# A change to a kernel

A Trainium2 kernel in raw Bass. Each change is traced through the code before it is run; then its result is given, and at the end why.

## The inputs

From the reference program:

~~~python
kernel_name = 'mk_decoder_postln_d4_seqx_r8_3918d8'
~~~

The reference program's inputs, by name, type and shape:

~~~text
x: float32 [8, 128, 256]
ctx_2048: float32 [8, 128, 256]
mask_BxS2_bk0: bool [8, 128]
L0_attn_w_qkv: float32 [3072, 256]
L0_attn_w_proj: float32 [256, 2048]
L0_xattn_Wq: float32 [512, 256]
L0_xattn_Wk: float32 [256, 64]
L0_xattn_Wv: float32 [256, 64]
L0_xattn_Wsk: float32 [256, 64]
L0_xattn_Wsv: float32 [256, 64]
L0_xattn_Wo: float32 [256, 256]
L0_ffn_weight: float32 [256, 256]
L0_ffn_lora_A: float32 [8, 16, 256]
L0_ffn_lora_B: float32 [8, 256, 16]
L0_ffn_router_w: float32 [8, 256]
L1_attn_Wq: float32 [256, 2048]
L1_attn_Wk: float32 [256, 2048]
L1_attn_Wv: float32 [256, 2048]
L1_attn_Wo: float32 [2048, 256]
L1_attn_lambda_init: float32 [16]
L1_xattn_gamma: float32 []
L1_ffn_gate_w: float32 [32, 256]
L1_ffn_Wg: float32 [32, 256, 96]
L1_ffn_Wu: float32 [32, 256, 96]
L1_ffn_Wd: float32 [32, 96, 256]
L1_ffn_cWg: float32 [16, 256, 128]
L1_ffn_cWu: float32 [16, 256, 128]
L1_ffn_cWd: float32 [16, 128, 256]
L2_attn_Wq: float32 [256, 256]
L2_attn_bq: float32 [256]
L2_attn_Wk: float32 [256, 256]
L2_attn_bk: float32 [256]
L2_attn_Wv: float32 [256, 256]
L2_attn_bv: float32 [256]
L2_attn_Wo: float32 [256, 256]
L2_attn_bo: float32 [256]
L2_xattn_w: float32 [256]
L2_xattn_u: float32 [256]
L2_ffn_Wg: float32 [16, 256]
L2_ffn_W1: float32 [16, 176, 256]
L2_ffn_W2: float32 [16, 256, 176]
L2_ffn_W3: float32 [16, 176, 256]
L2_ffn_W1s: float32 [352, 256]
L2_ffn_W2s: float32 [256, 352]
L2_ffn_W3s: float32 [352, 256]
L3_attn_in_proj_w: float32 [256, 1024]
L3_attn_conv_w: float32 [512, 1, 4]
L3_attn_conv_b: float32 [512]
L3_attn_x_proj_w: float32 [512, 160]
L3_attn_dt_proj_w: float32 [128, 512]
L3_attn_dt_proj_b: float32 [512]
L3_attn_out_proj_w: float32 [512, 256]
L3_attn_A_log: float32 [512, 16]
L3_attn_D_param: float32 [512]
L3_ffn_gate_w: float32 [8, 256]
L3_ffn_w1: float32 [8, 128, 256]
L3_ffn_w2: float32 [8, 256, 128]
L3_ffn_w3: float32 [8, 128, 256]
L3_ffn_sw1: float32 [128, 256]
L3_ffn_sw2: float32 [256, 128]
L3_ffn_sw3: float32 [128, 256]
~~~

## The kernel

This version passes the check below. Parts that the changes do not touch are left out, as marked.

~~~python
from collections import namedtuple
from contextlib import ExitStack
import numpy as np
import concourse.bass as bass
from concourse import mybir
F32 = mybir.dt.float32
F32R = mybir.dt.float32r
BF16 = mybir.dt.bfloat16
U16 = mybir.dt.uint16
U8 = mybir.dt.uint8
ALU = mybir.AluOpType
ACT = mybir.ActivationFunctionType
# ... lines 13 to 25 left out
CF = {}
CFN = 0
for _n, _w in (("id", 128), ("bm16", 8), ("cos", 128), ("sin", 128), ("lowq", 1), ("lowk", 1)):
    CF[_n] = (CFN, CFN + _w)
# ... lines 30 to 38 left out
def constants():
    p = np.arange(128)
    cf = np.zeros((128, CFN), np.float32)
    cf[:, CF["id"][0]:CF["id"][1]] = np.eye(128)
    cf[:, CF["bm16"][0]:CF["bm16"][1]] = 0.25 * (p[:, None] // 16 == np.arange(8)[None, :])
    d = p % 16
    j = (d % 8).astype(np.float32)
    theta = np.float32(10000.0) ** (np.float32(-2.0) * j / np.float32(16))
# ... lines 47 to 54 stand in the diff
    cb[:, CB["m0"][0]:CB["m0"][1]] = np.tile(m0, (1, 4))
    mc = np.where(p[:, None] >= p[None, :], 0.0, NEG)
    cb[:, CB["mc"][0]:CB["mc"][1]] = np.tile(mc, (1, 4))
# ... lines 58 to 61 left out
    for jb, segs in enumerate(WIN):
        for src, k0, n, col in segs:
            rel = (k0 + np.arange(n))[None, :] - (32 * jb + q)[:, None]
            ok = (rel <= 0) & (-rel < (64 if src else 32))
# ... lines 66 to 93 left out
        self.sem, self.base = sem, base
    def at(self, n):
        return self.sem, (self.base + n if n > 0 else 0)
class Engine:
    def __init__(self, e, sem):
        self.e, self.sem, self.n, self.seen = e, sem, 0, {}
    def wait_ge(self, sem, value):
        if value > self.seen.get(sem, 0):
            self.seen[sem] = value
            self.e.wait_ge(sem, value)
# ... lines 104 to 108 left out
    def mm(self, o, l, r, start, stop):
        return self.e.matmul(o, l, r, start=start, stop=stop, skip_group_check=True)
# ... lines 111 to 118 left out
    def st3(self, o, a, s, b, op0, op1):
        return self.e.scalar_tensor_tensor(out=o, in0=a, scalar=s, in1=b, op0=op0, op1=op1)
# ... lines 121 to 124 left out
def build(nc, A, out):
    with ExitStack() as ctx:
        def sb(name, shape, dt=F32):
            return ctx.enter_context(nc.sbuf_tensor(name, shape, dt))
        def sem(name):
            return ctx.enter_context(nc.semaphore(name))
        X = sb("X", [128, 8, 256])
        Y = sb("Y", [128, 8, 256])
        XT = sb("XT", [128, 2, 1024])
        CX = sb("CX", [128, 8, 256])
        CT = sb("CT", [128, 2, 1024])
        sm = sb("sm", [128, SMN])
        cf = sb("cf", [128, CFN])
# ... lines 138 to 152 left out
        banks = [ctx.enter_context(nc.psum_tensor(f"ps{i}", [128, 512], F32))[:, :] for i in range(8)]
# ... lines 154 to 170 left out
        def stage(**counts):
            made = {}
            for name, n in counts.items():
                if name not in sems:
                    sems[name], sent[name] = sem("s_" + name), 0
                made[name] = Signal(sems[name], sent[name])
                sent[name] += n
            return namedtuple("Stage", made)(**made)
# ... lines 179 to 191 stand in the diff
            return cf[:, CF[n][0]:CF[n][1]]
        def cbc(n):
            return cb[:, CB[n][0]:CB[n][1]]
        ident = cfc("id")
# ... lines 196 to 205 left out
        def four(i):
            return slice(512 * i, 512 * (i + 1))
        def tok(b):
            return slice(128 * b, 128 * (b + 1))
# ... lines 210 to 217 left out
        def loaded(k):
            return s_w[k % 3], 16 * (k // 3 + 1)
        Ends = namedtuple("Ends", "added aggr rstd normed xturned xt")
        N = {}
# ... lines 222 to 226 left out
        def need_xt(e, l, b):
            if l == 0:
                e.wait_ge(s_x, 16)
            else:
                e.wait_ge(*N[l - 1].xt.at(b + 1))
        def need_x(e, l, b):
            if l == 0:
                e.wait_ge(s_n, 16)
            else:
                e.wait_ge(*N[l - 1].normed.at(b + 1))
        def need_room(e, l):
            if l > 0:
                e.wait_ge(*N[l - 1].added.at(8))
        def dve_add(e, l, b, src, base=None, scalar=None):
            y = Y[:, b, :]
            need_x(e, l, b)
            if scalar is None:
                e.tt(y, src, X[:, b, :] if base is None else base, ALU.add).then_inc(N[l].added.sem, 1)
            else:
                e.st3(y, src, scalar, X[:, b, :], ALU.mult, ALU.add).then_inc(N[l].added.sem, 1)
            e.wait_ge(*N[l].added.at(b + 1))
            e.e.bn_stats(stt[:, b, :], y).then_inc(e.sem, e.up())
            e.settle()
            e.e.bn_aggr(mv[:, b, :], stt[:, b, :]).then_inc(N[l].aggr.sem, 1)
        def pool_rstd(e, l, b):
            e.wait_ge(*N[l].aggr.at(b + 1))
            e.ts(rs[:, b:b + 1], mv[:, b, 1:2], 1e-5, ALU.add).then_inc(e.sem, e.up())
            e.settle()
            e.tt(rs[:, b:b + 1], rs[:, b:b + 1], half[:, b:b + 1], ALU.pow).then_inc(N[l].rstd.sem, 1)
        def dve_norm(e, l, b):
            e.wait_ge(*N[l].rstd.at(b + 1))
            e.ts(X[:, b, :], Y[:, b, :], mv[:, b, 0:1], ALU.subtract, rs[:, b:b + 1], ALU.mult).then_inc(N[l].normed.sem, 1)
        def state_bank(l):
            return banks[7][:, 0:256]
        def need_state_bank(e, l, b):
            if b:
                e.wait_ge(*N[l].xt.at(b))
            elif l > 0 and l != 7:
                e.wait_ge(*N[l - 1].xt.at(8))
        def pe_turn_state(e, l, b):
            e.wait_ge(*N[l].normed.at(b + 1))
            need_state_bank(e, l, b)
            tp(e, state_bank(l)[:, 0:128], X[:, b, 0:128])
            tp(e, state_bank(l)[:, 128:256], X[:, b, 128:256]).then_inc(N[l].xturned.sem, 1)
        def act_copy_state(e, l, b):
            e.wait_ge(*N[l].xturned.at(b + 1))
            e.e.copy(XT[:, :, tok(b)], state_bank(l).rearrange("p (c n) -> p c n", c=2)).then_inc(N[l].xt.sem, 1)
        class Halves:
# ... lines 275 to 278 left out
            def act(self, e):
                need_room(e, self.l)
                for b in range(8):
                    need_xt(e, self.l, b)
                    e.e.copy(self.hi[:, :, tok(b)], XT[:, :, tok(b)]).then_inc(self.T.xh.sem, 1)
# ... lines 284 to 289 left out
        def dve_soft(e, bank, E, m, n, w, done):
            s3 = bank[:, 0:n * w].rearrange("p (n w) -> p n w", n=n)
            e3 = E[:, 0:n * w].rearrange("p (n w) -> p n w", n=n)
            e.red(m[:, 0:n], s3, ALU.max).then_inc(e.sem, e.up())
            e.settle()
            e.tt(e3, s3, m[:, 0:n].unsqueeze(2).broadcast_to([128, n, w]), ALU.subtract).then_inc(done.sem, 1)
        def pe_turn(e, E, T, n=4):
# ... lines 297 to 299 left out
        class GroupedAttention:
# ... lines 301 to 370 left out
            def pe_job(self, e, job):
# ... lines 372 to 380 left out
                elif job[0] == "v":
                    _, g, t0 = job
                    e.wait_ge(*loaded(first_chunk[self.l] + g // 2))
# ... lines 384 to 418 left out
            def pe(self, e):
# ... lines 420 to 422 left out
                for i in range(36):
                    if 0 <= i - 4:
                        j = i - 4
                        g, b = divmod(j, 4)
                        if b == 0 and g % 2 == 0:
                            for t0 in (0, 4):
                                e.wait_ge(*self.emptied["v", g, t0])
# ... lines 430 to 449 left out
            def dve_job(self, e, job):
                T, k = self.T, self.bank(job)
                if job[0] == "o":
# ... lines 453 to 460 left out
                    e.tt(Y[:, b, :], k[:, 0:256], X[:, b, :] if g == 0 else Y[:, b, :],
                         ALU.add).then_inc(T.taken_d.sem, 1)
                elif not self.by_act(job):
                    x, g, h, n = job
                    e.wait_ge(*T.worked.at(self.place[job] + 1))
                    to = self.q[g % 2][:, 1024 * h:1024 * (h + 1)] if x == "q" else self.k[g // 2 % 2]
                    e.e.tensor_copy(to[:, four(n)], k).then_inc(T.taken_d.sem, 1)
            def dve(self, e):
# ... lines 469 to 472 left out
                for i in range(36):
                    if 0 <= i - 2 < 32:
# ... lines 475 to 478 left out
                        e.red(r, self.E[j % 4].rearrange("p (h w) -> p h w", h=4), ALU.add).then_inc(e.sem, e.up())
# ... lines 480 to 492 left out
            def act_split(self, e, g):
                T = self.T
                for src, o, part in self.parts(g):
                    e.wait_ge(*loaded(first_chunk[self.l] + g // 2))
                    if g:
                        e.wait_ge(*T.worked.at(self.place[self.products(g - 1)[-1]] + 1))
                    e.e.copy(self.half(self.WH, o, 2 * src.shape[2]), src).then_inc(T.wh.sem, 1)
            def act_job(self, e, job):
# ... lines 501 to 504 left out
                if job[0] == "v":
                    _, g, t0 = job
                    e.e.copy(self.v[g // 2 % 2][:, 128 * t0:128 * (t0 + 4)], k).then_inc(T.taken_a.sem, 1)
                else:
                    x, g, h, n = job
                    to = self.q[g % 2][:, 1024 * h:1024 * (h + 1)]
                    e.e.copy(to[:, four(n)], k).then_inc(T.taken_a.sem, 1)
            def act(self, e):
# ... lines 513 to 517 left out
                for i in range(36):
                    if 0 <= i - 4:
# ... lines 520 to 524 left out
                        src = banks[4 + (2 * j + 1) % 3].rearrange("p (x h s c) -> p x h s c", x=2, h=2, s=8)
                        o3 = self.o[g % 2].rearrange("p (h n) -> p h n", h=2)
                        for h in range(2):
                            to = o3[:, h, :].rearrange("p (s m x c) -> p m x s c", s=8, m=4, x=2)[:, b]
# ... lines 529 to 531 left out
                    if 0 <= i - 3 < 32:
# ... lines 533 to 535 left out
                        e.e.copy(self.P[j % 2], banks[4 + 2 * j % 3]).then_inc(T.copied.sem, 1)
# ... lines 537 to 546 left out
            def pool(self, e):
                T = self.T
                def split(g):
                    for src, o, part in self.parts(g):
                        n = 2 * src.shape[2]
# ... lines 552 to 554 left out
                        e.tt(self.half(self.WL, o, n), src, self.half(self.WH, o, n), ALU.subtract).then_inc(T.wl.sem, 1)
                split(0)
                for i in range(34):
                    if 0 <= i - 2:
# ... lines 559 to 561 left out
                        e.tt(e3, e3, self.r[j % 3].unsqueeze(2).broadcast_to([128, 4, 128]),
                             ALU.mult).then_inc(T.scaled.sem, 1)
                    if i % 4 == 0 and i < 28:
                        split(i // 4 + 1)
# ... lines 566 to 571 stand in the diff
                room = Room((AR0, 11312))
                rounded = Room((R1, 12288))
                self.qt = room.ring(2, 1024)
                self.kt = room.ring(2, 1024)
                self.A, self.B = room.take(2048), room.take(2048)
                self.Y = Y[:, :, :].rearrange("p b n -> p (b n)")
                Qg, Kg = rounded.take(8 * 1024), rounded.take(4 * 1024)
                self.VP = room.ring(2, 8 * 4 * 36)
# ... lines 580 to 582 left out
                self.qt3 = [b.rearrange("p (c n) -> p c n", c=2) for b in self.qt]
                self.kt3 = [b.rearrange("p (c n) -> p c n", c=2) for b in self.kt]
                self.Q4 = Qg.rearrange("p (s k n) -> p s k n", s=2, n=128)
                self.K4 = Kg.rearrange("p (i s n) -> p i s n", i=2, s=2)
                W0 = W[:, self.k0 % 3, :]
                self.E = [W0[:, 2560 + 512 * i:3072 + 512 * i] for i in range(3)]
                self.P = [self.kt[0][:, four(i)] for i in range(2)]
                self.VT = [self.qt[0][:, 128 * i:128 * (i + 1)] for i in range(2)]
                self.OB = [self.qt[0][:, 256 * i:256 * (i + 1)] for i in (1, 2)]
                self.OU = [self.kt[1][:, four(i)] for i in range(2)]
# ... lines 593 to 599 stand in the diff
            def vp(self, b):
                return self.VP[b % 2].rearrange("p (g c j e) -> p g c j e", g=8, c=4, j=4)
            def pe(self, e):
# ... lines 603 to 630 stand in the diff
                        for c in range(2):
# ... lines 632 to 637 stand in the diff
                        j = i - 5
                        b, g = divmod(j, 8)
                        O = banks[(5, 1)[j // 4 % 2]]
# ... lines 641 to 644 left out
                        v4 = self.VP[b % 2].rearrange("p (g c e) -> p g c e", g=8, c=4)
# ... lines 646 to 648 left out
                    if 0 <= i - 3 < 64:
                        j = i - 3
                        e.wait_ge(*T.exped.at(j + 1))
# ... lines 652 to 669 stand in the diff
                            e.wait_ge(*N[l].added.at(b))
                        elif hf == 0:
                            e.wait_ge(*T.vcopied.at(2))
                        elif b < 6:
                            e.wait_ge(*T.vcopied.at(b + 3 if b + 3 <= 8 else 8))
                        e.wait_ge(*T.divided.at(2 * b + hf if hf else 0))
                        e.wait_ge(*T.lifted.at(2 * b + hf + 1))
                        for x in range(4):
                            t = tp(e, work[:, 36 * x:36 * (x + 1)], self.OU[hf][0:36, tok(x)])
                        t.then_inc(T.upright.sem, 1)
                    if t8 == 6 and 1 <= B <= 8:
                        b = B - 1
                        e.wait_ge(*T.divided.at(2 * b + 2))
                        for j in range(4):
                            t = tp(e, work[0:64, tok(j)], self.OB[b % 2][:, 64 * j:64 * (j + 1)])
                        t.then_inc(T.oturned.sem, 1)
                    if t8 == 0 and 2 <= B <= 9:
                        b = B - 2
                        e.wait_ge(*T.ocopied.at(b + 1))
                        for h in range(4):
                            t = e.mm(work[:, 0:256], self.AO[0:64, tok(h)], self.wo[0:64, h, :], h == 0, h == 3)
# ... lines 691 to 693 left out
            def dve(self, e):
                T, l = self.T, self.l
                for x in range(2):
# ... lines 697 to 718 stand in the diff
                    e.wait_ge(*T.valued.at(8 * (b - 1)))
                    for src, r0, n, c, p0, j in VPIECES:
                        t = e.e.tensor_copy(self.vp(b)[p0:p0 + n, :, c, j, 0:8],
                                            self.VT[b % 2][r0:r0 + n, 64 * src:64 * src + 64].rearrange("p (g d) -> p g d", g=8))
                    t.then_inc(T.vplaced.sem, 1)
                parts_k(0)
                parts_q(0, 0, self.B)
                parts_q(0, 1, self.Y)
                for i in range(77):
                    B, t8 = divmod(i, 8)
                    if (t8 == 3 or t8 == 6) and 1 <= B <= 8:
# ... lines 730 to 738 left out
                        for j in range(4):
                            t = e.tt(ob4[:, j], o4[:, :, j, 0:8], rc3[:, :, j].unsqueeze(2).broadcast_to([128, 4, 8]),
# ... lines 741 to 746 left out
                        dve_norm(e, l, B - 2)
                    if i >= 64:
# ... lines 749 to 760 stand in the diff
                    e.wait_ge(*T.scored.at(i + 1))
                    e.wait_ge(*T.turned.at(i - 2))
                    e.wait_ge(s_al, 16)
                    e.st3(E, banks[2 + i % 2], float(1.0 / np.sqrt(np.float32(8))), alibi[:, t8, :], ALU.mult,
                          ALU.add).then_inc(T.biased.sem, 1)
                    e.wait_ge(*T.biased.at(i + 1))
                    e.wait_ge(*T.exped.at(i - 2))
                    e.red(m[:, 0:1], E[:, 0:64], ALU.max, negate=True)
# ... lines 769 to 805 stand in the diff
                        e.wait_ge(*T.oturned.at(b + 1))
                        e.wait_ge(*T.wout.at(b))
                        a4 = self.AO.rearrange("p (h j q) -> p h j q", h=4, j=4)
                        k4 = banks[0][0:64, :].rearrange("p (j h q) -> p j h q", j=4, h=4)
                        for h in range(4):
                            t = e.e.copy(a4[0:64, h], k4[:, :, h, :])
                        t.then_inc(T.ocopied.sem, 1)
                    if 0 <= i - 3 < 64:
# ... lines 814 to 816 left out
                        e.e.copy(self.P[j % 2], banks[(4, 6)[j % 2]]).then_inc(T.copied.sem, 1)
                    if i < 64:
                        if i == 0 or (t8 == 5 and B < 7):
                            b = 0 if i == 0 else B + 1
# ... lines 821 to 832 stand in the diff
                            t = e.act(E[:, c0:c0 + n], E[:, c0:c0 + n], ACT.Exp, bias=m[:, j:j + 1])
                        t.then_inc(T.exped.sem, 1)
                    if t8 == 4 and 2 <= B <= 9:
                        act_copy_state(e, l, B - 2)
# ... lines 837 to 884 stand in the diff
                room = Room((AR0, 11312), (AR2, 5120))
                rounded = Room((R2, 7168))
# ... lines 887 to 895 left out
                self.T = T = stage(xh=8, xs=8, wh=24, wl=24, worked=160, taken_a=64, taken_d=88, scored=64, softed=64,
# ... lines 897 to 942 left out
            def pe_job(self, e, job):
# ... lines 944 to 952 left out
                elif job[0] == "v":
                    _, g, t0 = job
                    e.wait_ge(*T.wl.at(3 * g + 3))
                    e.wait_ge(*T.xs.at(t0 + 2))
# ... lines 957 to 1021 left out
            def dve_job(self, e, job):
                T, k = self.T, self.bank(job)
                if job[0] == "o":
# ... lines 1025 to 1032 left out
                    e.tt(Y[:, b, :], k[:, 0:256], X[:, b, :] if g == 0 else Y[:, b, :],
                         ALU.add).then_inc(T.taken_d.sem, 1)
                elif not self.by_act(job):
                    x, g, h, n = job
                    e.wait_ge(*T.worked.at(self.place[job] + 1))
                    to = (self.q if x == "q" else self.k)[g % 2][:, 1024 * h:1024 * (h + 1)]
                    e.e.tensor_copy(to[:, four(n)], k).then_inc(T.taken_d.sem, 1)
            def dve(self, e):
# ... lines 1041 to 1043 left out
                e.ts(self.lam, self.lam, 1.0, ALU.add).then_inc(e.sem, e.up())
# ... lines 1045 to 1051 left out
                for i in range(70):
# ... lines 1053 to 1056 left out
                    if 0 <= i - 3 < 64:
# ... lines 1058 to 1060 left out
                        e.tt(E[:, 0:256], E[:, 0:256], E[:, 256:512], ALU.add).then_inc(T.joined.sem, 1)
                    if 0 <= i - 2 < 64:
# ... lines 1063 to 1067 left out
                        e.red(r, self.E[j % 5].rearrange("p (h w) -> p h w", h=4), ALU.add).then_inc(e.sem, e.up())
# ... lines 1069 to 1081 left out
            def act_split(self, e, g):
                T = self.T
                for i, src in enumerate(self.parts(g)):
                    e.wait_ge(*loaded(first_chunk[self.l] + g // 2))
                    if g:
                        e.wait_ge(*T.worked.at(self.place[self.products(g - 1)[-1]] + 1))
                    e.e.copy(self.part(self.WH, i), src).then_inc(T.wh.sem, 1)
            def act_job(self, e, job):
# ... lines 1090 to 1093 left out
                if job[0] == "v":
                    _, g, t0 = job
                    e.e.copy(self.v[g % 2][:, 256 * t0:256 * (t0 + 2)], k).then_inc(T.taken_a.sem, 1)
                else:
                    x, g, h, n = job
                    to = (self.q if x == "q" else self.k)[g % 2][:, 1024 * h:1024 * (h + 1)]
                    e.e.copy(to[:, four(n)], k).then_inc(T.taken_a.sem, 1)
            def act(self, e):
# ... lines 1102 to 1108 left out
                for i in range(70):
                    if 0 <= i - 5 < 64:
# ... lines 1111 to 1113 left out
                        e.e.copy(self.o[j % 2], banks[4 + (2 * j + 1) % 3][:, 0:256]).then_inc(T.gathered.sem, 1)
                    if 0 <= i - 4 < 64:
# ... lines 1116 to 1118 left out
                        e.e.copy(self.P[j % 2], banks[4 + 2 * j % 3][:, 0:256]).then_inc(T.copied.sem, 1)
# ... lines 1120 to 1130 left out
            def pool(self, e):
                T = self.T
                def split(g):
                    for i, src in enumerate(self.parts(g)):
# ... lines 1135 to 1137 left out
                        e.tt(self.part(self.WL, i), src, self.part(self.WH, i), ALU.subtract).then_inc(T.wl.sem, 1)
# ... lines 1139 to 1150 left out
        class Routing:
# ... lines 1152 to 1174 left out
            def dve_top(self, e, src):
                E, k = self.E, self.k
                e.e.tensor_copy(self.pad[:, :, 0:E], src).then_inc(e.sem, e.up())
# ... lines 1178 to 1189 left out
            def dve_less_max(self, e, done):
                e.red(self.m, self.lg, ALU.max).then_inc(e.sem, e.up())
                e.settle()
                e.tt(self.ex, self.lg, self.m.unsqueeze(2).broadcast_to([128, 8, self.E]), ALU.subtract).then_inc(done.sem, 1)
# ... lines 1194 to 1196 left out
            def dve_share(self, e, s):
                e.red(s, self.ex, ALU.add).then_inc(e.sem, e.up())
# ... lines 1199 to 1201 left out
                e.tt(self.ex, self.ex, s.unsqueeze(2).broadcast_to([128, 8, self.E]), ALU.mult).then_inc(e.sem, e.up())
# ... lines 1203 to 1206 left out
        class Lora:
# ... lines 1208 to 1218 left out
            def pe(self, e):
                T, l = self.T, self.l
                e.wait_ge(*loaded(first_chunk[l]))
                self.R.pe(e, self.wr, T.logits)
                for i in range(11):
                    b = i - 2
                    if 0 <= b < 8:
# ... lines 1226 to 1229 left out
                        if b >= 2:
                            e.wait_ge(*N[l].added.at(b - 1))
# ... lines 1232 to 1235 left out
                    if i < 8:
# ... lines 1237 to 1239 left out
                        e.mm(k, XT[:, 1, tok(i)], self.wa[:, 1, :], False, True).then_inc(T.ranked.sem, 1)
# ... lines 1241 to 1265 left out
            def act(self, e):
                T, l = self.T, self.l
                self.R.act_exp(e, T.lessmax, T.lexped)
                for i in range(11):
                    if 0 <= i - 2 < 8:
# ... lines 1271 to 1273 left out
                        e.e.copy(self.at[b % 2], banks[3][:, 0:128]).then_inc(T.copied.sem, 1)
# ... lines 1275 to 1279 left out
        class ColumnAttention:
# ... lines 1281 to 1290 left out
            def pe(self, e):
                T, l = self.T, self.l
                need_room(e, l)
                for i in range(71):
# ... lines 1295 to 1314 left out
                    if i < 64:
# ... lines 1316 to 1320 left out
                        e.mm(banks[i % 3], X[:, b, tok(qc)], self.KB[b % 2][:, four(hp)], True, True).then_inc(T.scored.sem, 1)
# ... lines 1322 to 1329 left out
            def dve(self, e):
                T, l = self.T, self.l
                need_room(e, l)
                for i in range(71):
                    b = i // 8 - 1
                    if i % 8 == 4 and i >= 12:
# ... lines 1336 to 1343 left out
                        e.tt(ox.rearrange("p (n d) -> p n d", n=16), o3[:, :, 0:16],
                             rc.unsqueeze(2).broadcast_to([128, 16, 16]), ALU.mult).then_inc(T.divided.sem, 1)
# ... lines 1346 to 1354 left out
            def act(self, e):
                T, l = self.T, self.l
                e.wait_ge(*T.ones.at(1))
                for c in range(2):
                    e.e.copy(self.v4[:, c, :, 0:16], CT[:, c, :].rearrange("p (b d) -> p b d", d=16)).then_inc(T.vplaced.sem, 1)
                for i in range(71):
                    if 0 <= i - 2 < 64:
# ... lines 1362 to 1364 left out
                        e.e.copy(self.P[j % 3], banks[3 + j % 2]).then_inc(T.copied.sem, 1)
# ... lines 1366 to 1370 left out
            def pool(self, e):
# ... lines 1372 to 1374 left out
                for b in range(8):
                    e.wait_ge(s_y, 32)
                    e.wait_ge(*T.scored.at(8 * (b - 1)))
                    e.tt(self.KB[b % 2].rearrange("p (h n) -> p h n", h=8), CX[:, b, :].unsqueeze(1).broadcast_to([128, 8, 256]),
                         cfc("bm16").unsqueeze(2).broadcast_to([128, 8, 256]), ALU.mult).then_inc(T.keyed.sem, 1)
# ... lines 1380 to 1392 left out
        class Experts:
            LAG = 2
            def __init__(self, l, units, free, turn, entries, scaled_in):
# ... lines 1396 to 1403 left out
                c2 = 2 * count
# ... lines 1405 to 1485 left out
            def pe(self, e):
                T, c2 = self.T, 2 * self.count
# ... lines 1488 to 1547 left out
            def dve_run(self, e):
                T, c2 = self.T, 2 * self.count
# ... lines 1550 to 1591 left out
            def act_run(self, e):
                T, c2 = self.T, 2 * self.count
# ... lines 1594 to 1703 left out
        class RotaryAttention:
# ... lines 1705 to 1884 left out
            def pool(self, e):
# ... lines 1886 to 1894 left out
                def keys(m):
                    b, c = divmod(m, 2)
                    e.wait_ge(*T.roped.at(4 * (b // 4) + 4))
                    e.wait_ge(*T.scored.at(2 * m - 6))
                    e.tt(self.KB[m % 4].rearrange("p (h n) -> p h n", h=8),
                         self.k3[:, c, tok(b)].unsqueeze(1).broadcast_to([128, 8, 128]),
                         cfc("bm16").unsqueeze(2).broadcast_to([128, 8, 128]), ALU.mult).then_inc(T.keyed.sem, 1)
# ... lines 1902 to 2032 left out
        class Mamba:
# ... lines 2034 to 2218 left out
            def dve_squares(self, e, b):
                T, rm, sq = self.T, self.rm[b], self.sq[b]
# ... lines 2221 to 2593 left out
        wkv = WeightedKeyValues(7)
# ... lines 2595 to 2597 left out
        at, place = 0, {}
# ... lines 2599 to 2670 left out
def pack(inputs):
    I = {k: np.asarray(v) for k, v in inputs.items()}
# ... lines 2673 to 2677 left out
    if 0 in LAYERS:
        wq, wp = I["L0_attn_w_qkv"], I["L0_attn_w_proj"]
# ... lines 2680 to 2747 left out
    cf, cb, al, sel = constants()
# ... lines 2749 to 2759 left out
def kernel(**inputs):
# ... lines 2761 to 2763 left out
    arrays, A = {}, {}
    for name, a in pack(inputs).items():
        arrays[f"in_{name}"] = a
        A[name] = nc.dram_tensor(f"in_{name}", a.shape, mybir.dt.from_np(a.dtype), kind="ExternalInput").ap()
# ... lines 2768 to 2771 left out
~~~

## The check

Each version is built for the chip and then run in the instruction-level simulator with its race detector on. The run must end, and the outputs must be finite and agree with the reference within bounds. A version can fail by a data race, a semaphore race, a deadlock, NaN or inf, wrong values, a read of memory that it has not written, or a refusal by the build. The simulator fills memory that was never written with NaN and refuses most reads of bytes that still belong to an earlier tile. The race detector takes semaphore waits and drains, with what follows from them, as order. Queue order serves between TensorE's matmuls and transposes, except in the row-tile case below; on another engine it does not order a compute instruction's write after an earlier compute instruction's read, whatever the distance. It also counts as data races, when nothing orders them, two engines on one PSUM bank and 32-partition quadrant, reads included; two matmuls from different row tiles of one tiling mode into one bank and quadrant; and two Pool instructions in which different Q7 cores both read or both write the same 16 partitions, the cores being counted from each operand's start partition. A wait on an engine's compute instruction covers its earlier compute instructions. Most reads of SBUF or PSUM bytes last written under another tensor's name are refused, padding included.

## Change 1, to the kernel above

~~~diff
--- before.py
+++ after.py
@@ -47,8 +47,8 @@
     ang = (np.arange(1, 129, dtype=np.float32)[None, :] * theta[:, None].astype(np.float32)).astype(np.float32)
     cf[:, CF["cos"][0]:CF["cos"][1]] = np.cos(ang)
     cf[:, CF["sin"][0]:CF["sin"][1]] = np.sin(ang) * np.where(d < 8, -1.0, 1.0)[:, None]
-    cf[:, CF["lowq"][0]] = -1.0 * (p % 32 // 8 == 2)
-    cf[:, CF["lowk"][0]] = -1.0 * (p % 32 // 8 == 1)
+    cf[:, CF["lowq"][0]] = -1.0 * (p % 32 % 3 == 2)
+    cf[:, CF["lowk"][0]] = -1.0 * (p % 32 % 3 == 1)
     cb = np.zeros((128, CBN), np.float32)
     cb[:, CB["idb"][0]:CB["idb"][1]] = np.eye(128)
     m0 = np.where(p[:, None] % 16 == p[None, :] % 16, 0.0, NEG)
@@ -179,13 +179,13 @@
         s_own = {n: sem("s_own_" + n) for n in ("pe", "dve", "act", "pool", "sp")}
         s_x, s_c, s_n, s_y, s_al, s_sel, s_m, s_out = (sem("s_" + n) for n in ("x", "c", "n", "y", "al", "sel", "m", "out"))
         s_w = [sem(f"s_w{i}") for i in range(3)]
-        s_q = [sem(f"s_q{i}") for i in range(2)]
-        s_k = [sem(f"s_k{i}") for i in range(2)]
-        s_b = [sem(f"s_b{i}") for i in range(2)]
+        s_q = [sem(f"s_q{i}") for i in range(6)]
+        s_k = [sem(f"s_k{i}") for i in range(3)]
+        s_b = [sem(f"s_b{i}") for i in range(3)]
         s_sh, s_table = [sem(f"s_sh{i}") for i in range(3)], sem("s_table")
-        sq = nc.dram_tensor("sq", (2, 2, 16, 3, 8, 512), F32).ap()
+        sq = nc.dram_tensor("sq", (2, 2, 16, 8, 3, 512), F32).ap()
         shd = nc.dram_tensor("shd", (48, 1024), F32).ap()
-        sk = nc.dram_tensor("sk", (2, 2, 8, 3, 8, 512), F32).ap()
+        sk = nc.dram_tensor("sk", (2, 2, 8, 8, 3, 512), F32).ap()
         def smc(n):
             return sm[:, SM[n][0]:SM[n][1]]
         def cfc(n):
@@ -566,6 +566,7 @@
                 for b in range(8):
                     pool_rstd(e, self.l, b)
         class WindowAttention:
+            PARTS = ((0, 0, 128), (0, 128, 512), (1, 0, 512))
             def __init__(self, l):
                 self.l = l
                 self.k0 = first_chunk[l]
@@ -593,7 +594,7 @@
                 self.wq = W0[:, 0:1024].rearrange("p (c n) -> p c n", c=4)
                 self.wkv = W0[:, 1024:1536].rearrange("p (i c n) -> p i c n", i=4, c=2)
                 self.wo = W0[:, 1536:2560].rearrange("p (h n) -> p h n", h=4)
-                self.T = stage(zeroed=5, padded=2, wproj=8, qcopied=4, kcopied=4, phi=6, plo=6, vproj=8, vcopied=8,
+                self.T = stage(zeroed=2, wproj=12, qcopied=6, kcopied=6, phi=9, plo=9, vproj=8, vcopied=8,
                                vplaced=8, scored=64, biased=64, maxed=64, exped=64, turned=64, copied=64, valued=64,
                                lifted=16, upright=16, divided=16, oturned=8, ocopied=8, wout=8)
                 released[self.k0] = self.T.wout.at(8)
@@ -603,28 +604,45 @@
                 T, l = self.T, self.l
                 work = banks[0]
                 need_room(e, l)
-                for n in range(2):
-                    e.wait_ge(*loaded(self.k0))
-                    e.wait_ge(s_y, 32)
-                    for b in range(4 * n, 4 * n + 4):
+                e.wait_ge(*loaded(self.k0))
+                e.wait_ge(s_y, 32)
+                def queries(p, s, k):
+                    n, t0, t1 = self.PARTS[p]
+                    for c in range(4):
+                        t = e.mm(k[:, 0:t1 - t0], self.wq[:, c, tok(s)],
+                                 (CT if c < 2 else XT)[:, c % 2, 512 * n + t0:512 * n + t1], c == 0, c == 3)
+                    t.then_inc(T.wproj.sem, 1)
+                def keys(p, i, k):
+                    n, t0, t1 = self.PARTS[p]
+                    src = XT if i == 0 else CT
+                    for c in range(2):
+                        t = e.mm(k[0:64, 0:t1 - t0], self.wkv[:, 2 * i, c, :], src[:, c, 512 * n + t0:512 * n + t1], c == 0,
+                                 c == 1)
+                    t.then_inc(T.wproj.sem, 1)
+                for p in range(2):
+                    for b in range(1) if p == 0 else range(1, 4):
                         need_xt(e, l, b)
-                    for c2 in range(2):
-                        e.wait_ge(*T.kcopied.at(2 * n))
-                        e.wait_ge(*T.qcopied.at(2 * n + c2))
-                        for c in range(4):
-                            t = e.mm(work, self.wq[:, c, tok(c2)], (CT if c < 2 else XT)[:, c % 2, four(n)], c == 0, c == 3)
-                        t.then_inc(T.wproj.sem, 1)
+                    for s in range(2):
+                        queries(p, s, banks[4 * p + s])
                     for i in range(2):
-                        e.wait_ge(*T.qcopied.at(2 * n + 2))
-                        e.wait_ge(*T.kcopied.at(2 * n + i))
-                        src = XT if i == 0 else CT
-                        e.mm(work[0:64, :], self.wkv[:, 2 * i, 0, :], src[:, 0, four(n)], True, False)
-                        e.mm(work[0:64, :], self.wkv[:, 2 * i, 1, :], src[:, 1, four(n)], False,
-                             True).then_inc(T.wproj.sem, 1)
+                        keys(p, i, banks[4 * p + 2 + i])
+                def last_part(x):
+                    if x == 0:
+                        e.wait_ge(*T.vcopied.at(1))
+                        for b in range(4, 8):
+                            need_xt(e, l, b)
+                    e.wait_ge(*T.qcopied.at(4 + min(x, 2)))
+                    e.wait_ge(*T.kcopied.at(4 + max(x - 2, 0)))
+                    if x < 2:
+                        queries(2, x, work)
+                    else:
+                        keys(2, x - 2, work)
                 def vals(b):
-                    if b < 2:
-                        e.wait_ge(*T.kcopied.at(4))
-                        e.wait_ge(*T.vcopied.at(b))
+                    if b == 0:
+                        e.wait_ge(*T.qcopied.at(1))
+                    elif b == 1:
+                        e.wait_ge(*T.kcopied.at(6))
+                        e.wait_ge(*T.vcopied.at(1))
                     else:
                         e.wait_ge(*T.divided.at(2 * (b - 2) + 1))
                     for i, src in ((0, XT), (1, CT)):
@@ -632,6 +650,7 @@
                             t = e.mm(work[:, 64 * i:64 * (i + 1)], src[:, c, tok(b)], self.wkv[:, 2 * i + 1, c, :], c == 0,
                                      c == 1)
                     t.then_inc(T.vproj.sem, 1)
+                vals(0)
                 for i in range(77):
                     B, t8 = divmod(i, 8)
                     if 0 <= i - 5 < 64:
@@ -652,18 +671,20 @@
                         e.wait_ge(*T.copied.at(j - 1))
                         pe_turn(e, self.E[j % 3], banks[(4, 6)[j % 2]]).then_inc(T.turned.sem, 1)
                     if i < 64:
-                        if i == 0:
-                            vals(0)
                         if t8 == 5 and B < 7:
                             vals(B + 1)
                         r, s = 32 * (t8 % 4), t8 // 4
                         k = banks[2 + i % 2]
                         e.wait_ge(*T.biased.at(i - 1))
-                        e.wait_ge(*T.plo.at(3 if B < 4 else 6))
+                        e.wait_ge(*T.kcopied.at(4))
+                        e.wait_ge(*T.qcopied.at(4))
+                        e.wait_ge(*T.plo.at(3 if B == 0 else 6 if B < 4 else 9))
                         for j, mems, k0, n, col in SCORES:
                             t = e.mm(k[:, col:col + mems * n], self.Q4[r:r + 24, s, 4 * B + j, :],
                                      self.K4[r:r + 24, 0:mems, s, 128 * B + k0:128 * B + k0 + n], True, True)
                         t.then_inc(T.scored.sem, 1)
+                        if i < 4:
+                            last_part(i)
                     if (t8 == 2 or t8 == 5) and 1 <= B <= 8:
                         b, hf = B - 1, int(t8 == 5)
                         if hf == 0 and b:
@@ -697,22 +718,30 @@
                     e.wait_ge(*T.zeroed.at(x + 1))
                     for _, _, n, c, p0, j in VPIECES:
                         e.e.memset(self.vp(x)[p0:p0 + n, :, c, j, 8:9], 1.0).then_inc(e.sem, e.up())
-                for n in range(2):
+                def copy_keys(p, i):
+                    n, t0, t1 = self.PARTS[p]
+                    k = banks[4 * p + 2 + i] if p < 2 else banks[0]
+                    e.wait_ge(*T.wproj.at(4 * p + 3 + i))
+                    e.e.tensor_copy(self.kt3[n][0:64, 1 - i, t0:t1], k[0:64, 0:t1 - t0]).then_inc(T.kcopied.sem, 1)
+                def parts_k(p):
+                    n, t0, t1 = self.PARTS[p]
+                    s4 = self.A.rearrange("p (i s n) -> p i s n", i=2, s=2)[:, :, :, t0:t1]
+                    to = self.K4[:, :, :, 512 * n + t0:512 * n + t1]
+                    e.wait_ge(*T.phi.at(3 * p + 1))
                     for i in range(2):
-                        e.wait_ge(*T.wproj.at(4 * n + 3 + i))
-                        e.e.tensor_copy(self.kt3[n][0:64, 1 - i, :], banks[0][0:64, :]).then_inc(T.kcopied.sem, 1)
-                def parts_k(n):
-                    s4 = self.A.rearrange("p (i s n) -> p i s n", i=2, s=2)
-                    to = self.K4[:, :, :, four(n)]
-                    e.wait_ge(*T.phi.at(3 * n + 1))
-                    e.st3(to, to, cfc("lowk"), s4, ALU.mult, ALU.add).then_inc(T.plo.sem, 1)
-                def parts_q(n, s, sg):
-                    src = sg.rearrange("p (h k q) -> p h k q", h=4, q=32)
-                    to = self.Q4[:, s, 16 * n:16 * n + 16, :].rearrange("p k (h q) -> p h k q", h=4)
-                    e.wait_ge(*T.phi.at(3 * n + s + 2))
+                        t = e.st3(to[:, i], to[:, i], cfc("lowk"), s4[:, i], ALU.mult, ALU.add)
+                    t.then_inc(T.plo.sem, 1)
+                def parts_q(p, s, sg):
+                    n, t0, t1 = self.PARTS[p]
+                    src = sg.rearrange("p (h k q) -> p h k q", h=4, q=32)[:, :, t0 // 32:t1 // 32]
+                    to = self.Q4[:, s, 16 * n + t0 // 32:16 * n + t1 // 32, :].rearrange("p k (h q) -> p h k q", h=4)
+                    e.wait_ge(*T.phi.at(3 * p + s + 2))
                     for h in range(4):
                         t = e.st3(to[:, h], to[:, h], cfc("lowq"), src[:, h], ALU.mult, ALU.add)
                     t.then_inc(T.plo.sem, 1)
+                for p in range(2):
+                    for i in range(2):
+                        copy_keys(p, i)
                 def place_values(b):
                     e.settle()
                     e.wait_ge(*T.vcopied.at(b + 1))
@@ -749,12 +778,20 @@
                         continue
                     if i == 0:
                         place_values(0)
-                    if i == 8:
+                    if i == 2:
+                        copy_keys(2, 0)
                         parts_k(1)
-                    if i == 10:
+                    if i == 3:
+                        copy_keys(2, 1)
                         parts_q(1, 0, self.B)
+                    if i == 4:
+                        parts_q(1, 1, self.Y)
+                    if i == 12:
+                        parts_k(2)
+                    if i == 14:
+                        parts_q(2, 0, self.B)
                     if i == 22:
-                        parts_q(1, 1, self.A)
+                        parts_q(2, 1, self.A)
                     if t8 == 5 and B < 7:
                         place_values(B + 1)
                     E, m = self.E[i % 3], self.m[i % 3]
@@ -769,37 +806,84 @@
                     e.red(m[:, 1:2], E[:, 64:192], ALU.max, negate=True)
                     e.red(m[:, 2:4], E[:, 192:512].rearrange("p (j w) -> p j w", j=2), ALU.max,
                           negate=True).then_inc(T.maxed.sem, 1)
+            def act_queries(self, e, p, s):
+                T = self.T
+                n, t0, t1 = self.PARTS[p]
+                e.wait_ge(*T.wproj.at(4 * p + s + 1))
+                k = banks[4 * p + s] if p < 2 else banks[0]
+                e.e.copy(self.qt3[n][:, s, t0:t1], k[:, 0:t1 - t0]).then_inc(T.qcopied.sem, 1)
+            def act_parts_k(self, e, p):
+                n, t0, t1 = self.PARTS[p]
+                e.wait_ge(s_k[p], 128)
+                for i in range(2):
+                    t = e.e.copy(self.K4[:, i, :, 512 * n + t0:512 * n + t1],
+                                 self.A.rearrange("p (i s n) -> p i s n", i=2, s=2)[:, i, :, t0:t1])
+                t.then_inc(self.T.phi.sem, 1)
+            def act_parts_q(self, e, p, s, sg):
+                n, t0, t1 = self.PARTS[p]
+                e.wait_ge(s_q[2 * p + s], 64)
+                e.e.copy(self.Q4[:, s, 16 * n + t0 // 32:16 * n + t1 // 32, :].rearrange("p k (h q) -> p h k q", h=4),
+                         sg.rearrange("p (h k q) -> p h k q", h=4, q=32)[:, :, t0 // 32:t1 // 32]).then_inc(self.T.phi.sem, 1)
+            def send_q(self, e, p, s):
+                n, t0, t1 = self.PARTS[p]
+                e.wait_ge(*self.T.qcopied.at(2 * p + s + 1))
+                e.e.dma_start(sq[n, s].rearrange("g d v n -> (g d) v n")[:, :, t0:t1],
+                              self.qt3[n][:, s, t0:t1].unsqueeze(1).broadcast_to([128, 3, t1 - t0])).then_inc(s_b[p], 16)
+            def send_k(self, e, p, i):
+                n, t0, t1 = self.PARTS[p]
+                e.wait_ge(*self.T.kcopied.at(2 * p + 2))
+                e.e.dma_start(sk[n, i].rearrange("g d v n -> (g d) v n")[:, :, t0:t1],
+                              self.kt3[n][0:64, i, t0:t1].unsqueeze(1).broadcast_to([64, 3, t1 - t0])).then_inc(s_b[p], 16)
+            def bring_q(self, e, p, s, sg):
+                n, t0, t1 = self.PARTS[p]
+                s3 = sg.rearrange("p (h n) -> p h n", h=4)[:, :, t0:t1]
+                for r in range(4):
+                    src = sq[n, s].rearrange("(r h) d v n -> r (d v) h n", r=4)[r][:, :, t0:t1]
+                    e.e.dma_start(s3[32 * r:32 * r + 24], src).then_inc(s_q[2 * p + s], 16)
+            def bring_k(self, e, p):
+                n, t0, t1 = self.PARTS[p]
+                s4 = self.A.rearrange("p (i s n) -> p i s n", i=2, s=2)[:, :, :, t0:t1]
+                for r in range(4):
+                    for i in range(2):
+                        src = sk[n, i].rearrange("(s r) d v n -> r (d v) s n", s=2)[r][:, :, t0:t1]
+                        e.e.dma_start(s4[32 * r:32 * r + 24, i], src).then_inc(s_k[p], 16)
+            def act_late(self, e, i):
+                if i < 2:
+                    self.act_queries(e, 2, i)
+                if i == 2:
+                    self.act_parts_k(e, 1)
+                if i == 3:
+                    self.act_parts_q(e, 1, 0, self.B)
+                if i == 4:
+                    self.act_parts_q(e, 1, 1, self.Y)
+                if i == 12:
+                    self.act_parts_k(e, 2)
+                if i == 14:
+                    self.act_parts_q(e, 2, 0, self.B)
+                if i == 22:
+                    self.act_parts_q(e, 2, 1, self.A)
             def act(self, e):
                 T, l = self.T, self.l
                 need_room(e, l)
-                for n in range(2):
-                    for c2 in range(2):
-                        e.wait_ge(*T.wproj.at(4 * n + c2 + 1))
-                        e.e.copy(self.qt3[n][:, c2, :], banks[0]).then_inc(T.qcopied.sem, 1)
-                def parts_k(n):
-                    e.wait_ge(s_k[n], 128)
-                    e.e.copy(self.K4[:, :, :, four(n)],
-                             self.A.rearrange("p (i s n) -> p i s n", i=2, s=2)).then_inc(T.phi.sem, 1)
-                def parts_q(n, s, sg):
-                    e.wait_ge(s_q[s], 64 * (n + 1))
-                    e.e.copy(self.Q4[:, s, 16 * n:16 * n + 16, :].rearrange("p k (h q) -> p h k q", h=4),
-                             sg.rearrange("p (h k q) -> p h k q", h=4, q=32)).then_inc(T.phi.sem, 1)
-                e.wait_ge(s_b[0], 192)
-                e.wait_ge(*T.zeroed.at(5))
-                s3 = self.Y.rearrange("p (h n) -> p h n", h=4)
-                for r in range(4):
-                    e.e.dma_start(s3[32 * r:32 * r + 24],
-                                  sq[0, 1].rearrange("(r h) v d n -> r (v d) h n", r=4)[r]).then_inc(s_q[1], 16)
-                parts_k(0)
-                parts_q(0, 0, self.B)
-                parts_q(0, 1, self.Y)
+                self.act_queries(e, 0, 0)
+                self.act_queries(e, 0, 1)
+                self.send_q(e, 0, 1)
+                e.wait_ge(s_b[0], 64)
+                e.wait_ge(*N[l - 1].normed.at(8))
+                self.bring_q(e, 0, 1, self.Y)
+                self.act_queries(e, 1, 0)
+                self.act_queries(e, 1, 1)
+                self.act_parts_k(e, 0)
+                self.act_parts_q(e, 0, 0, self.B)
+                self.act_parts_q(e, 0, 1, self.Y)
+                e.wait_ge(s_b[1], 64)
                 for i in range(77):
                     B, t8 = divmod(i, 8)
                     if (t8 == 2 or t8 == 5) and 1 <= B <= 8:
                         b, hf = B - 1, int(t8 == 5)
                         e.wait_ge(*T.valued.at(8 * b + 4 * hf + 4))
                         e.wait_ge(*T.upright.at(2 * b + hf - 1))
-                        e.wait_ge(s_b[1], 192)
+                        e.wait_ge(s_b[2], 64)
                         e.e.copy(self.OU[hf][0:36, :], banks[(5, 1)[hf]][0:36, :]).then_inc(T.lifted.sem, 1)
                     if t8 == 7 and 1 <= B <= 8:
                         b = B - 1
@@ -821,12 +905,7 @@
                             e.wait_ge(*T.vproj.at(b + 1))
                             e.wait_ge(*T.vplaced.at(b - 1))
                             e.e.copy(self.VT[b % 2], banks[0][:, 0:128]).then_inc(T.vcopied.sem, 1)
-                        if i == 8:
-                            parts_k(1)
-                        if i == 10:
-                            parts_q(1, 0, self.B)
-                        if i == 22:
-                            parts_q(1, 1, self.A)
+                        self.act_late(e, i)
                         E, m = self.E[i % 3], self.m[i % 3]
                         e.wait_ge(*T.maxed.at(i + 1))
                         for j, (c0, n) in enumerate(SEG):
@@ -837,48 +916,38 @@
             def pool(self, e):
                 T = self.T
                 need_room(e, self.l)
-                for x in self.VP + [self.A, self.B, self.Y]:
-                    if x is self.Y:
-                        e.wait_ge(*N[self.l - 1].normed.at(8))
+                for x in self.VP:
                     e.e.memset(x, 0.0).then_inc(T.zeroed.sem, 1)
                 for b in range(8):
                     pool_rstd(e, self.l, b)
             def sp(self, e):
                 T = self.T
-                def bring_k(n):
-                    e.wait_ge(*T.kcopied.at(2 * n + 2))
-                    for i in range(2):
-                        for v in range(3):
-                            e.e.dma_start(sk[n, i, :, v], self.kt3[n][0:64, i, :]).then_inc(s_b[n], 16)
-                    e.wait_ge(s_b[n], 96)
-                    e.wait_ge(*T.zeroed.at(5))
-                    e.wait_ge(*T.plo.at(n))
-                    s4 = self.A.rearrange("p (i s n) -> p i s n", i=2, s=2)
-                    for r in range(4):
-                        for i in range(2):
-                            e.e.dma_start(s4[32 * r:32 * r + 24, i],
-                                          sk[n, i].rearrange("(s r) v d n -> r (v d) s n", s=2)[r]).then_inc(s_k[n], 16)
-                def send_q(n):
-                    e.wait_ge(*T.qcopied.at(2 * n + 2))
-                    for s in range(2):
-                        for v in range(3):
-                            e.e.dma_start(sq[n, s, :, v], self.qt3[n][:, s, :]).then_inc(s_b[n], 16)
-                    e.wait_ge(s_b[n], 192)
-                def bring_q(n, s, sg):
-                    s3 = sg.rearrange("p (h n) -> p h n", h=4)
-                    for r in range(4):
-                        e.e.dma_start(s3[32 * r:32 * r + 24],
-                                      sq[n, s].rearrange("(r h) v d n -> r (v d) h n", r=4)[r]).then_inc(s_q[s], 16)
-                bring_k(0)
-                send_q(0)
-                bring_q(0, 0, self.B)
-                bring_k(1)
-                send_q(1)
-                e.wait_ge(*T.plo.at(2))
-                bring_q(1, 0, self.B)
-                e.wait_ge(*T.plo.at(4))
-                e.wait_ge(s_q[1], 64)
-                bring_q(1, 1, self.A)
+                need_room(e, self.l)
+                self.send_q(e, 0, 0)
+                self.send_k(e, 0, 0)
+                self.send_k(e, 0, 1)
+                e.wait_ge(s_b[0], 64)
+                self.bring_k(e, 0)
+                self.bring_q(e, 0, 0, self.B)
+                for s in range(2):
+                    self.send_q(e, 1, s)
+                for i in range(2):
+                    self.send_k(e, 1, i)
+                e.wait_ge(s_b[1], 64)
+                e.wait_ge(*N[self.l - 1].normed.at(8))
+                self.bring_k(e, 1)
+                self.bring_q(e, 1, 0, self.B)
+                self.bring_q(e, 1, 1, self.Y)
+                for s in range(2):
+                    self.send_q(e, 2, s)
+                for i in range(2):
+                    self.send_k(e, 2, i)
+                e.wait_ge(s_b[2], 64)
+                e.wait_ge(*T.plo.at(5))
+                self.bring_k(e, 2)
+                self.bring_q(e, 2, 0, self.B)
+                e.wait_ge(*T.plo.at(7))
+                self.bring_q(e, 2, 1, self.A)
         class DifferenceAttention:
             def __init__(self, l):
                 self.l = l
~~~

### Trace

1. Hunks in order.
 - `lowq`/`lowk`: mask becomes `p % 32 % 3`.
 - `s_q` 6, `s_k` 3, `s_b` 3; DRAM `sq`, `sk` laid out (.., 8, 3, 512).
 - `PARTS` added: three parts, (0,0,128), (0,128,512), (1,0,512).
 - `stage`: `zeroed=2`, `wproj=12`, `qcopied`/`kcopied` 6, `phi`/`plo` 9; `padded` dropped.
 - `pe`: parts 0 and 1 projected into `banks[4 * p + ...]`, part 2 into bank 0 by `last_part`; `vals(0)` moved ahead; score waits changed.
 - `dve`: `copy_keys`, `parts_k`, `parts_q` per part, at i = 2, 3, 4, 12, 14, 22.
 - `act`: helper methods, `act_late`, sends and brings.
 - `pool`: memsets of A, B and Y removed.
 - `sp`: rewritten around the three parts.

2. Layout. `sq[n, s].rearrange("g d v n -> (g d) v n")` gives 128 rows of 3 copies; the source is a step-0 broadcast, which the Trainium skill permits for a DMA source. `bring_q` reads `(d v)`, strides 1536 and 512, which merge into 24 rows, row = 3d + v. So v = row % 3, and `p % 32 % 3` picks the same copy that `p % 32 // 8` picked before. Consistent for both q and k.

3. Counts. `wproj` per part is 2 queries and 2 keys, 12 in all; `act_queries` waits 4p+s+1, `copy_keys` 4p+3+i. ACT increments `phi` in order k0, q00, q01, k1, q10, q11, k2, q20, q21 = 1..9; DVE waits 3p+1 and 3p+s+2. These match. Each `s_b[p]` gets 4 DMAs = 64, `s_k[p]` 8 = 128, each `s_q` 4 = 64; every wait is for the full total, so no early partial increments can meet it.

4. Is staging reused too early? Part 0 lands in columns 0:128 and part 1 in 128:512 of A, B and Y, disjoint. `bring_k(2)` overwrites A after `plo.at(5)` = k1 and q10, so A and B are both read out. `bring_q(2, 1, A)` waits `plo.at(7)` = k2. Y is first written after `N[l - 1].normed.at(8)` on both ACT and SP. Closed by those waits.

5. Do P, VT and OU overwrite staging still being sent? VT[0] is `qt[0]` columns 0:128; ACT waits `s_b[0]` 64 and `s_b[1]` 64 before its loop. OU is in `kt[1]`, and ACT waits `s_b[2]` 64. Closed.

6. Removed memsets. Rows 24..31 of each 32-group in A and B are no longer written by this layer, yet `act_parts_k` copies all 128 partitions. Scores read `r:r + 24` only, so values do not leak. Whether earlier layers wrote those arena bytes lies in lines left out. Y's rows were written by the previous layer's adds. The order after old users of A, formerly through `zeroed`, now comes from `need_room(e, self.l)` at the top of `sp`. Not a finding.

7. Deadlock? PE before its loop: `vals(0)` waits `qcopied.at(1)`; at i=0 scores wait `kcopied` 4, `qcopied` 4 and `plo` 3, all produced ahead of the loops. `last_part(0)` waits `vcopied.at(1)`, made by ACT at i=0. x=1 and x=2 wait `qcopied` 5 and 6, from `act_late(0)` and `act_late(1)`. DVE at i=2 waits `wproj` 11, issued at PE i=2 behind scores that need `biased` 1: available. DVE at i=3 waits `wproj` 12; PE at i=3 needs `biased` 2 and `kcopied` 5, both produced at DVE i≤2. At i=8 `plo.at(6)` comes from DVE i=4; at i=32 `plo.at(9)` comes from i=22. No cycle.

8. Banks in the opening projection. p=0: queries in 0, 1, keys in 2, 3. p=1: queries in `banks[4]`, `banks[5]`, keys in `banks[6]`, `banks[7]`. Their later users: scores on 2 and 3 wait `kcopied.at(4)`; turns on 4 and 6 and values on 5 and 1 follow the same waits on the PE; bank 0 is reused after `qcopied.at(1)`. Those exits are sound.

9. Entry to bank 7. `state_bank(l)` is `banks[7][:, 0:256]`, for every layer. The previous layer's `act_copy_state` reads all 128 partitions of it for b = 0..7 and then increments `xt`. `keys(1, 1, banks[7])` writes partitions 0..63, columns 0:384. Which wait puts that write after the copy of b=7? PE waits `need_room` = `N[l - 1].added.at(8)`, `loaded`, `s_y`, then `need_xt` for b = 0 and b = 1..3, so at most `N[l - 1].xt.at(4)`.

10. Does `added.at(8)` cover it? No: turn 7 itself waits `normed.at(8)`, which follows the add, and the ACT copy follows the turn. Does the PE's own earlier work cover it? `need_state_bank` for b=7 waits `xt.at(7)`, covering the copies up to b=6 only. The copy of b=7 signals `xt.at(8)`, and the first PE wait for that is `need_xt` for b = 4..7 inside `last_part(0)`, at loop i=0. `qcopied`, an ACT instruction queued after the copy, would cover it, but its first wait is in `vals(0)`, after `keys(1, 1)` has been issued. Weight and `s_y` DMAs carry no such order in the printed lines.

11. The consequence. The ACT read of bank 7 and the PE write there share quadrants 0 and 1. The Trainium skill states that two engines on one bank and quadrant at once raise a collision, and the check counts it as a race when nothing orders them. The old code never used bank 7 for projections: its projections all went to `work`, bank 0. The tail of layer l-1 that issues turn 7 is left out, so an unseen later PE wait on `xt.at(8)` cannot be excluded; nothing printed suggests one.

12. Weighing. Counts, layouts, staging reuse and liveness hold. The unwritten-row question depends on unseen arena use. Bank 7 is the open place: a write by PE with only `xt.at(4)` or `xt.at(7)` behind it, against the last state copy. The forecast is a data race found on bank 7 at the start of the window layer.

Verdict before the run: it fails with a data race (chance of passing: 32 in 100).

### Result

The version failed with a data race.

~~~text
PsumBankConflict: PSUM bank conflict (core 0): PE WRITE(ps7) and the earlier Activation READ(ps7) both use PSUM bank 7, partitions 0-31, and nothing orders them: the earlier instruction is Activation instruction #244 and engine PE is only synchronized with Activation instructions through #243.
Prior Instruction I-18824 : ACT TensorCopy wait:S[s_xturned]>=8 out=[dt.float32@XT_set+896:[[2048, 128], [1024, 2], [1, 128]]] in=[dt.float32@ps7_set:[[512, 128], [1, 256]]]  update:S[s_xt]++1
Current Instruction I-1482 :  PE Matmult out=[dt.float32@ps7_set:[[512, 64], [1, 384]]] in=[dt.float32@CT_set+128:[[2048, 128], [1, 384]], dt.float32@W_set+5376:[[12288, 128], [1, 64]]] start_tensor_calc=True stop_tensor_calc=False tile_size=(128, 64) tile_position=(0, 0) 
~~~

## Trying a fix

Steps 9 to 11 found this. Activation #244, the ps7 read waiting xturned>=8, signals xt 8; PE I-1482, 64 by 384 from CT, is the first matmul of keys(1, 1, banks[7]), ordered through #243 only. It needs N[l - 1].xt.at(8) before it; no other projection writes bank 7.

~~~diff
--- before.py
+++ after.py
@@ -626,4 +626,6 @@
                         queries(p, s, banks[4 * p + s])
                     for i in range(2):
+                        if p == 1 and i == 1:
+                            need_xt(e, l, 7)
                         keys(p, i, banks[4 * p + 2 + i])
                 def last_part(x):
~~~

need_xt with b = 7 waits for xt 8, signalled by the last state copy, so that read precedes the write to bank 7. The copy belongs to the previous layer and needs nothing from this one, and last_part already takes the same wait, so a deadlock is unlikely. No count changes. The remaining risk is a hidden fault: rows 24 to 31 of the staging buffers without their memsets, or a race over old arena users in left-out lines. Chance of passing: 77 in 100.

The patched version passed the check.

The run confirms that the wait removes the conflict and that no other fault stops the check; the patched version was not run on a chip. The patch cures the fault and keeps the spread over eight banks. It gives up only the overlap of `keys(1, 1)` with the last state copy. An alternative that was not run is to put this product in `banks[0]`, with its own waits and a matching read in `copy_keys`.

## Why change 1 failed

The deciding rule, that two engines on one PSUM bank and 32-partition quadrant need order between them, comes from the check and from the Trainium skill's page on PSUM. Before the change the opening projections all used `banks[0]`, so none of them touched the state bank. A chip would be exposed too: the same page measures `PSUM_COLLISION` and wrong reads when such accesses overlap, and the matmul could also overwrite the bank before the copy. Actual timing was not run.

The trace in hindsight. The forecast was right, and steps 9 and 10 decided it. Step 8's "Those exits are sound" stands for the reuse after the projections. Step 11 rested on a left-out tail of the previous layer; the message settles that no later PE wait covered the copy. Step 6 left open whether rows 24 to 31 of A and B were ever written; the failing run does not settle it, but the patched version, which leaves those lines as they were, met no refused read.

To carry over. When a projection is moved from one bank to several, find for each new bank the last accesses by other engines, reads and writes, in the quadrants that will be written, including those of earlier layers. Some chain of waits must order the new write after them; a wait that reaches only the access before the last, as `xt.at(7)` did here, is one short.
